# A change to a kernel

A Trainium2 kernel in Tile for eight cores. Each change is traced through the code before it is run; then its result is given, and at the end why.

## The inputs

From the reference program:

~~~python
kernel_name = 'mk_vit_tower_d1_tok_img512_r4_b00faf'
~~~

The reference program's inputs, by name, type and shape, before any split over the cores:

~~~text
x: bfloat16 [128, 2, 104, 104]
L0_tok_gamma: bfloat16 [10, 104, 104]
L0_tok_beta: bfloat16 [10, 104, 104]
L0_tok_W: bfloat16 [128, 10, 8, 8]
L0_tok_b: bfloat16 [128]
L0_attn_Wq: bfloat16 [128, 128]
L0_attn_bq: bfloat16 [128]
L0_attn_Wv: bfloat16 [128, 128]
L0_attn_bv: bfloat16 [128]
L0_attn_hyperplanes: bfloat16 [17, 5]
L0_ffn_ln1_g: bfloat16 [128]
L0_ffn_ln1_b: bfloat16 [128]
L0_ffn_Wq: bfloat16 [128, 128]
L0_ffn_bq: bfloat16 [128]
L0_ffn_Wk: bfloat16 [128, 128]
L0_ffn_bk: bfloat16 [128]
L0_ffn_Wv: bfloat16 [128, 128]
L0_ffn_bv: bfloat16 [128]
L0_ffn_Wo: bfloat16 [128, 128]
L0_ffn_bo: bfloat16 [128]
L0_ffn_gate_W: bfloat16 [128, 8]
L0_ffn_gate_b: bfloat16 [8]
L0_ffn_W1: bfloat16 [8, 128, 512]
L0_ffn_b1: bfloat16 [8, 512]
L0_ffn_W2: bfloat16 [8, 512, 128]
L0_ffn_b2: bfloat16 [8, 128]
~~~

## The kernel

This version passes the check below. Parts that the changes do not touch are left out, as marked.

~~~python
import math
import numpy as np
import concourse.bass as bass
import concourse.tile as tile
from concourse import mybir
A = mybir.ActivationFunctionType
ALU = mybir.AluOpType
AX = mybir.AxisListType
F32 = mybir.dt.float32
F16 = mybir.dt.float16
BF = mybir.dt.bfloat16
SQ128 = 1.0 / math.sqrt(128.0)
CNT = 10 * 104 * 104
GROUPS = ((0, 1), (2, 3), (4, 5), (6,), (7,))
NTS = {2: 18, 1: 14}
NT = 18
def input_shard_spec():
    return {"x": (("core_a", "core_b", "hbm"), None, None, None)}
def _consts():
    c16 = {}
    c16["ident"] = np.eye(128)
    ones = np.zeros((128, 128))
    ones[0] = 1
    c16["ones"] = ones
    m1 = np.eye(128)
    m1[127] = -1
    m1[:, 127] = 0
    c16["m1"] = m1
    c16["U"] = np.triu(np.ones((128, 128)), 1)
    c16["all1"] = np.ones((128, 128))
    c32, c32b = {}, {}
    p = np.arange(128)
    k4 = (p % 8) % 4
    wa, wc = (k4 == 0) * 1.0, (k4 == 3) * 1.0
    one = np.ones(128)
    c32["sw"] = np.stack([5 * one, -2 * one, -2 * wa, -2 * wc, wa, wc], 1)
    sel = np.zeros((128, 2, 104))
    for half in range(2):
        for b in range(8):
            for py in range(13):
                sel[(half * 8 + b) * 8:(half * 8 + b) * 8 + 8, half, py * 8 + b] = 1.0 / CNT
    c32["sel"] = sel.reshape(128, 208)
    bm = np.zeros((128, 8, 16))
    bm[p, p // 16] = 1
    c32b["bm"] = bm.reshape(128, 128)
    ev = ((p // 16) % 2 == 0) * 1.0
    c32b["par"] = np.stack([ev, 1 - ev], 1)
    c32b["tm"] = np.stack([(p >= 22) & (p < 63), (p >= 64) & (p < 106), p < 127], 1) * 1.0
    c32b["one"] = np.ones((128, 128))
    tv = c32b["tm"][:, 0] + c32b["tm"][:, 1]
    vm = np.stack([np.ones(128), tv, c32b["tm"][:, 2]] * 2, 1)
    c32b["vm"] = np.repeat(vm, 8, 1)
    c32b["neg"] = (vm - 1) * 8192.0
    c32b["slot"] = p[:, None] + 128.0 * np.arange(7)[None]
    c32b["tri"] = np.tile((64.0 * (np.arange(8)[None] < np.arange(8)[:, None])).reshape(1, 64), (128, 1))
    c32b["ktile"] = np.tile(np.repeat(64.0 * np.arange(NT), 8)[None], (128, 1))
    c32b["rev"] = np.tile(np.arange(8, 0, -1.0), (128, 6))
    return c16, c32, c32b
class K:
    pass
def kernel(tc, ins, outs):
    nc = tc.nc
    I = lambda n: ins["L0_" + n][tuple(slice(None) for _ in ins["L0_" + n].shape)]
    mm = nc.tensor.matmul
    V, S, P, T = nc.vector, nc.scalar, nc.gpsimd, nc.tensor
    import contextlib
    with contextlib.ExitStack() as es:
        cp = es.enter_context(tc.sbuf_pool(name="const", bufs=1))
        sp = es.enter_context(tc.sbuf_pool(name="work", bufs=2))
        ps = es.enter_context(tc.psum_pool(name="ps", bufs=2))
        def ps1(shape, dt, name):
            return ps.tile(shape, dt, name=name, tag="S", bufs=1)
        def psx(shape, dt, name):
            return ps.tile(shape, dt, name=name, tag="X", bufs=1)
        def pmm(shape, dt, name):
            return ps.tile(shape, dt, name=name, tag="mm", bufs=2)
        mh = cp.tile([128, 3], F32, name="mh")
        V.memset(mh[:], -0.5)
        def rpow(out, in_, eps, ex):
            P.tensor_scalar(out=out, in0=in_, scalar1=eps, scalar2=None, op0=ALU.add)
            P.tensor_tensor(out=out, in0=out, in1=ex, op=ALU.pow)
        c16, c32, c32b = _consts()
        def pack(d, np_dt, dt, nm):
            arr = np.concatenate([d[k] for k in d], 1).astype(np_dt)
            t = cp.tile([128, arr.shape[1]], dt, name=nm)
            nc.sync.dma_start(out=t[:], in_=nc.inline_tensor(np.ascontiguousarray(arr), name=nm + "_d")[:, :])
            o = 0
            r = {}
            for k in d:
                r[k] = (o, o + d[k].shape[1])
                o += d[k].shape[1]
            return lambda k, p0=0, p1=128: t[p0:p1, r[k][0]:r[k][1]]
        x = ins["x"]
        xg = sp.tile([128, 6032], BF, name="xg", tag="Pt", bufs=1)
        xs = xg[:, 0:2704]
        nc.sync.dma_start(out=xs, in_=x[:, :, :, :].rearrange("b c (k r) w -> (b c k) (r w)", r=26))
        xwt = sp.tile([128, 6912], BF, name="xwt", tag="stgC", bufs=1)
        xw = [xwt[0:104, 3328 * hf:3328 * hf + 3328].rearrange("p (c r w) -> p c r w", c=2, r=16) for hf in range(2)]
# ... lines 99 to 101 left out
        def load_x(hf):
            xv = x[8 * hf:8 * hf + 8, :, :, :]
            t = xwt[0:104, 3328 * hf:3328 * hf + 3328].rearrange("p (c r) -> p c r", c=2)
            for c in range(2):
                nc.sync.dma_start(out=t[8:96, c, :], in_=bass.AP(tensor=xv.tensor, offset=xv.offset + 10816 * c + 416, ap=[[832, 11], [21632, 8], [1, 1664]]))
            nc.sync.dma_start(out=xw[hf][0:8, :, 4:16, :], in_=xv[:, :, 0:12, :])
            nc.sync.dma_start(out=xw[hf][96:104, :, 0:12, :], in_=xv[:, :, 92:104, :])
        gbt = xg[0:65, 2704:6032].rearrange("p (a c r w) -> p a c r w", a=2, c=2, r=8)
        gb_raw = [gbt[:, 0], gbt[:, 1]]
        def load_gb(i, n):
            v = I(n)
            for c in range(2):
                nc.sync.dma_start(out=gb_raw[i][:, c].rearrange("p r w -> p (r w)"), in_=bass.AP(tensor=v.tensor, offset=v.offset + 10816 * c, ap=[[21632, 5], [832, 13], [1, 832]]))
        k16 = pack(c16, np.float16, F16, "k16")
        load_gb(0, "tok_gamma")
        load_x(0)
        k32a = pack(c32, np.float32, F32, "k32a")
        k32b = pack(c32b, np.float32, F32, "k32b")
        k32 = lambda k, *a: (k32a if k in c32 else k32b)(k, *a)
        cwr = cp.tile([128, 640], BF, name="cwr")
        nc.sync.dma_start(out=cwr[:], in_=I("tok_W").rearrange("e c r w -> e (c r w)"))
        load_gb(1, "tok_beta")
        W = {}
        for n in ("attn_Wq", "attn_Wv", "ffn_Wq", "ffn_Wk", "ffn_Wv", "ffn_Wo"):
            W[n] = cp.tile([128, 128], BF, name=n)
            nc.sync.dma_start(out=W[n][:], in_=I(n)[:, :])
        load_x(1)
        gw_w = cp.tile([128, 8], BF, name="gatew")
        nc.sync.dma_start(out=gw_w[:], in_=I("ffn_gate_W")[:, :])
        w1r = sp.tile([128, 8, 512], BF, name="w1r", tag="hid", bufs=1)
        wcat = cp.tile([128, 8, 1152], BF, name="wcat")
        RN = {}
        rows = cp.tile([1, 800], BF, name="rows")
        o = 0
        for n in ("tok_b", "attn_bv", "ffn_bo", "ffn_gate_b", "attn_bq", "ffn_bq", "ffn_bk"):
            ap = I(n)
            w = 8 if n == "ffn_gate_b" else 128
            RN[n] = (o, o + w)
            nc.sync.dma_start(out=rows[:, o:o + w], in_=ap.unsqueeze(0))
            o += w
        row = lambda n: rows[:, RN[n][0]:RN[n][1]]
        colb = cp.tile([128, 3], BF, name="colb")
        for i, n in enumerate(("ffn_ln1_g", "ffn_ln1_b", "ffn_bv")):
            nc.sync.dma_start(out=colb[:, i:i + 1], in_=I(n).unsqueeze(1))
        hyp = I("attn_hyperplanes")
        hy = cp.tile([128, 5], BF, name="hy")
        nc.sync.dma_start(out=hy[:], in_=bass.AP(tensor=hyp.tensor, offset=hyp.offset, ap=[[0, 8], [5, 16], [1, 5]]))
        hr = cp.tile([1, 5], BF, name="hr")
        nc.sync.dma_start(out=hr[:], in_=hyp[16:17, :])
        hbd = cp.tile([128, 8, 16], BF, name="hbd")
        V.memset(hbd[:], 0.0)
        V.tensor_tensor(out=hbd[:, :, 0:5], in0=k32("bm").rearrange("p (h y) -> p h y", h=8)[:, :, 0:5], in1=hy[:].unsqueeze(1).to_broadcast([128, 8, 5]), op=ALU.mult)
        hrow = cp.tile([1, 8, 16], BF, name="hrow")
        V.memset(hrow[:], 0.0)
        V.tensor_copy(hrow[:, :, 0:5], hr[:].unsqueeze(1).to_broadcast([1, 8, 5]))
        col = cp.tile([128, 3], F32, name="col")
        V.tensor_copy(col[:], colb[:])
        ident = k16("ident")
        identb = cp.tile([128, 128], BF, name="identb")
        V.tensor_copy(identb[:], ident)
        ones_row = k16("ones", 0, 1)
        sq = sp.tile([128, 2704], BF, name="sqs", tag="every", bufs=1)
        red = cp.tile([128, 2, 6], F32, name="red")
        xr = xs.rearrange("p (r w) -> p r w", w=104)
        qr = sq[:].rearrange("p (r w) -> p r w", w=104)
        def ecol(a):
            e = a[:, :, 0:4]
            return bass.AP(tensor=e.tensor, offset=e.offset, ap=[e.ap[0], e.ap[1], [100 * e.ap[2][0], 2], e.ap[2]])
        for n, f in enumerate((lambda a: a, ecol, lambda a: a[:, 0:4], lambda a: a[:, 22:26], lambda a: ecol(a[:, 0:4]), lambda a: ecol(a[:, 22:26]))):
            ii = f(xr)
            V.tensor_reduce(out=red[:, 0, n:n + 1], in_=ii, axis=AX.XYZ if len(ii.shape) == 4 else AX.XY, op=ALU.add)
            S.activation(f(qr), ii, A.Square, accum_out=red[:, 1, n:n + 1])
        wsum = cp.tile([128, 2], F32, name="wsum")
        V.tensor_tensor(out=red[:], in0=red[:], in1=k32("sw").unsqueeze(1).to_broadcast([128, 2, 6]), op=ALU.mult)
        V.tensor_reduce(out=wsum[:], in_=red[:], axis=AX.X, op=ALU.add)
        stp = pmm([104, 2, 2], F32, "stp")
        for hf in range(2):
            mm(stp[:, hf, :], lhsT=k32("sel")[:, 104 * hf:104 * hf + 104], rhs=wsum[:], start=True, stop=True)
        st = cp.tile([104, 2, 2], F32, name="st")
        V.tensor_copy(st[:], stp[:])
        imv = cp.tile([104, 3, 2], F32, name="imv")
        V.tensor_tensor(out=imv[:, 0, :], in0=st[:, :, 0], in1=st[:, :, 0], op=ALU.mult)
        V.tensor_tensor(out=imv[:, 0, :], in0=st[:, :, 1], in1=imv[:, 0, :], op=ALU.subtract)
        rpow(imv[:, 1, :], imv[:, 0, :], 1e-7, mh[0:104, 0:2])
        V.scalar_tensor_tensor(imv[:, 2, :], st[:, :, 0], -1.0, imv[:, 1, :], ALU.mult, ALU.mult)
        wt = cp.tile([128, 5, 128], BF, name="wt")
        pt = ps1([128, 5, 128], BF, "wtp")
        for s in range(5):
            T.transpose(pt[:, s, :], cwr[:, 128 * s:128 * s + 128], identb[:])
        S.copy(wt[:], pt[:])
        gT = cp.tile([128, 5, 13, 13], F16, name="gT")
        bT_ = cp.tile([128, 5, 170], BF, name="bT")
        V.memset(bT_[:, :, 169:170], 0.0)
        bT = bT_[:, :, 0:169].rearrange("k s (py px) -> k s py px", px=13)
        ar = sp.tile([128, 8832], F16, name="ar", tag="stgB", bufs=1)
# ... lines 197 to 204 left out
        gBt = sp.tile([128, 6912], F16, name="gBt", tag="stgA", bufs=1)
# ... lines 206 to 208 left out
        B1 = cp.tile([128, 3, 128], F32, name="B1")
# ... lines 210 to 217 left out
        bop = cp.tile([128, 128], F16, name="bop")
# ... lines 219 to 224 left out
        for n, bn in (("attn_Wq", "attn_bq"), ("ffn_Wq", "ffn_bq"), ("ffn_Wk", "ffn_bk")):
            t = cp.tile([128, 2, 2, 128], BF, name=n + "p")
            P.memset(t[:], 0.0)
            r = sp.tile([1, 2, 128], BF, name="rbp", tag="rbp")
# ... lines 229 to 237 left out
            bc = cp.tile([128, 2], F32, name=bn + "c")
# ... lines 239 to 243 left out
        thr = cp.tile([128, 1], F32, name="thr")
        V.tensor_scalar(out=thr[:], in0=pbb[:, 0:1], scalar1=-1.0, scalar2=None, op0=ALU.mult)
        bvt = cp.tile([128, 4, 128], F32, name="bvt")
# ... lines 247 to 250 left out
        nsq = cp.tile([128, 3, 8], F32, name="nsq")
        for i, (n, bn) in enumerate((("attn_Wq", "attn_bq"), ("ffn_Wq", "ffn_bq"), ("ffn_Wk", "ffn_bk"))):
            w2sq = sp.tile([128, 128], F32, name="w2sq", tag="w2sq")
            V.tensor_tensor(out=w2sq[:], in0=W[n][:], in1=W[n][:], op=ALU.mult)
            V.tensor_reduce(out=nsq[:, i], in_=w2sq[:].rearrange("p (h d) -> p h d", h=8), axis=AX.X, op=ALU.add)
            b2sq = sp.tile([1, 128], F32, name="b2sq", tag="b2sq")
            V.tensor_tensor(out=b2sq[:], in0=row(bn), in1=row(bn), op=ALU.mult)
            bs = sp.tile([1, 8], F32, name="bs", tag="bs")
# ... lines 259 to 262 left out
        nq = cp.tile([128, 3, 8], F32, name="nq")
        V.tensor_copy(nq[:], pn[:].rearrange("p (a h) -> p a h", a=3))
        V.tensor_tensor(out=nq[:, 1], in0=nq[:, 1], in1=nq[:, 2], op=ALU.add)
        nC = cp.tile([128, 2, 4], F32, name="nC")
# ... lines 267 to 270 left out
        for i in range(4):
            t = cp.tile([128, 4, 8, 17], F16, name=f"V{i}")
# ... lines 273 to 277 left out
        for i in range(4):
            t = cp.tile([128, 2, 3, 234], BF, name=f"E{i}")
# ... lines 280 to 283 left out
        hall = cp.tile([128, 8, 3, 128], F32, name="hall")
        yall = cp.tile([128, 8, 3, 128], BF, name="yall")
        Rall = cp.tile([128, 16, 24], F32, name="Rall")
        km7 = cp.tile([128, 1], F32, name="km7")
        V.memset(km7[:], -7.0)
        def tokenizer(hf):
            xn = ar[0:104, 0:3584].rearrange("p (c r w) -> p c r w", c=2, r=16)
            Y = ar[0:104, 3584:7168].rearrange("p (x u c r w) -> p x u c r w", x=14, u=2, c=2, r=8)
# ... lines 292 to 302 left out
            Pt = sp.tile([128, 5, 170, 8], F16, name="Pt", tag="Pt", bufs=1)
# ... lines 304 to 324 left out
        TL = lambda t, j: t[:, 106 * j:106 * j + 128]
        def lnstats(src):
            s6 = sp.tile([128, 3, 6], F32, name="s6", tag="s6")
            mv = sp.tile([128, 3, 2], F32, name="mv", tag="mv")
            for i in range(3):
                V.bn_stats(out=s6[:, i], in_=src[:, i])
            for i in range(3):
                V.bn_aggr(out=mv[:, i], in_=s6[:, i])
            rs = sp.tile([128, 3], F32, name="rs", tag="rs")
            rpow(rs[:], mv[:, :, 1], 1e-5, mh[:])
            return mv, rs
        def norm(eng, src, mv, rs, name):
            xn = sp.tile([128, 3, 128], F16, name=name, tag=name)
            for i in range(3):
                eng.tensor_scalar(out=xn[:, i], in0=src[:, i], scalar1=mv[:, i, 0:1], scalar2=rs[:, i:i + 1], op0=ALU.subtract, op1=ALU.mult)
            return xn
        def transp(xn, name, bufs=2, scale=None):
            pt = pmm([128, 340], F16, "ntp")
            for j in (1, 0, 2):
                T.transpose(TL(pt, j), xn[:, j], ident)
            xT = sp.tile([128, 340], F16, name=name, tag=name, bufs=bufs)
            if scale is None:
                V.tensor_copy(xT[:], pt[:])
            else:
                V.tensor_scalar(out=xT[:], in0=pt[:], scalar1=scale[0], scalar2=scale[1], op0=ALU.mult, op1=ALU.add)
            return xT
        def proj(n, bn, xT, name):
            pq = pmm([128, 2, 170], F32, "pq")
            for a in range(2):
                for b in range(2):
                    mm(pq[:, a], lhsT=Wp[n][:, a, b, :], rhs=xT[:, 170 * b:170 * b + 170], start=(b == 0), stop=(b == 1), skip_group_check=True)
            q = sp.tile([128, 2, 170], F16, name=name, tag=name)
            for a in range(2):
                S.activation(q[:, a], pq[:, a], A.Identity, bias=Bp[n][:, a:a + 1])
            return q
        def masked(q, name):
            t = sp.tile([128, 2, 384], F16, name=name, tag=name)
            for o0, c0, w, b in ((0, 0, 128, 0), (256, 42, 128, 1), (128, 106, 64, 0), (192, 0, 64, 1)):
                V.tensor_scalar(out=t[:, :, o0:o0 + w], in0=q[:, :, c0:c0 + w], scalar1=k32("par")[:, b:b + 1], scalar2=None, op0=ALU.mult)
            return t
# ... lines 365 to 378 left out
        def scores(*jobs):
            for s0, d0 in ((0, 0), (256, 169), (128, 338)):
                for dst, km, q, u in jobs:
                    for j in range(2):
                        g_ = 2 * (u % 2) + j
                        mm(dst[:, j, d0:d0 + 169], lhsT=km[32 * g_:32 * g_ + 32, u // 2, s0:s0 + 128], rhs=q[32 * g_:32 * g_ + 32, u // 2, 0:169], start=True, stop=True, skip_group_check=True, tile_position=(32 * g_, 0))
        def dotjob(r):
            st = prs[r // 4]
            d = psx([128, 2, 512], F32, "dot")
            return d, st.bm, st.bt, r % 4
        def same(d):
            smt = sp.tile([128, 2, 507], BF, name="sm", tag="sm")
            S.activation(smt[:], d[:, :, 0:507], A.Relu, bias=km7[:], scale=2.0)
            return smt
        def expo(sc, which, u, escale):
            E = Et[ecount[0] % 4]
            ecount[0] += 1
            S.activation(E[:, :, :, 0:169], sc[:, :, 0:507].rearrange("p j (s t) -> p j s t", s=3), A.Exp, bias=nC[:, which, u:u + 1], scale=escale)
            return E
        def av(po, E, u, v):
            for j in range(2):
                h = 2 * u + j
                f = E[:, j].rearrange("p s t -> p (s t)")
                for o, terms in ((0, ((0, 0), (468, 2))), (2, ((234 + 42, 1), (468 + 42, 3))), (1, ((106, 0), (234 - 64, 1), (468 + 106, 2), (468 - 64, 3)))):
                    for n, (c0, vs) in enumerate(terms):
                        mm(po[:, o, h, :], lhsT=f[:, c0:c0 + 128], rhs=v[:, vs, h, :], start=(n == 0), stop=(n == len(terms) - 1), skip_group_check=True)
        def divide(po, slot, dt, name):
            R = Rall[:, slot].rearrange("p (a h) -> p a h", a=3)
            V.reciprocal(R, po[:, :, :, 16])
            O = sp.tile([128, 3, 8, 16], dt, name=name, tag=name)
            V.tensor_tensor(out=O[:], in0=po[:, :, :, 0:16], in1=R.unsqueeze(3).to_broadcast([128, 3, 8, 16]), op=ALU.mult)
            return O[:].rearrange("p a h d -> p a (h d)")
        def ppo():
            return ps.tile([128, 3, 8, 17], F32, name="po", tag="po", bufs=2)
        class Pair:
            pass
        prs = [Pair() for _ in range(8)]
        def prep1(p):
            st = prs[p]
            h = hall[:, p]
            mv, rs = lnstats(h)
            yield
            xn = norm(P, h, mv, rs, "xn1")
            yield
            xT = transp(xn, "x1T")
            yield
            st.q = proj("attn_Wq", "attn_bq", xT, "q1")
            st.v1 = Vt[p % 2]
            vproj("attn_Wv", xT, True, st.v1)
            yield
            pbt = pmm([128, 340], F32, "pbt")
            mm(pbt[:], lhsT=hbd[:].rearrange("p h y -> p (h y)"), rhs=st.q[:].rearrange("p a t -> p (a t)"), start=True, stop=True)
            st.km = masked(st.q, "k1m")
            st.bt = sp.tile([128, 2, 170], F16, name="bt", tag="bt")
            V.tensor_scalar(out=st.bt[:].rearrange("p a t -> p (a t)"), in0=pbt[:], scalar1=thr[:], scalar2=0.5, op0=ALU.is_ge, op1=ALU.subtract)
            yield
            st.bm = masked(st.bt, "btm")
            yield
        def prep2(p):
            st = prs[p]
            h = hall[:, p]
            O = divide(st.po1, 2 * p, F32, "O1")
            yield
# ... lines 442 to 445 left out
            yield
            st.xT2 = transp(xn, "x2T", bufs=3)
            yield
            st.k2 = proj("ffn_Wk", "ffn_bk", st.xT2, "k2")
# ... lines 450 to 452 left out
            st.v2 = Vt[2 + p % 2]
            vproj("ffn_Wv", st.xT2, False, st.v2)
            yield
        def post2(p):
            st = prs[p]
            O = divide(st.po2, 2 * p + 1, F16, "O2")
            yield
            pt = pmm([128, 3, 128], F16, "otp")
            for i in range(3):
                T.transpose(pt[:, i], O[:, i], ident)
            OT = sp.tile([128, 3, 128], F16, name="OT", tag="OT")
            S.copy(OT[:], pt[:])
            yield
            pr2 = pmm([128, 3, 128], F32, "pr2")
            for j in range(3):
                mm(pr2[:, j], lhsT=TL(st.xT2, j), rhs=ident, start=True, stop=False, skip_group_check=True)
                mm(pr2[:, j], lhsT=ones_m, rhs=bop[:], start=False, stop=False, skip_group_check=True)
                mm(pr2[:, j], lhsT=OT[:, j], rhs=W["ffn_Wo"][:], start=False, stop=True, skip_group_check=True)
            mv, rs = lnstats(pr2)
            yield
            g_ = next(g for g in GROUPS if p in g)
            lead, off = prs[g_[0]], 3 * g_.index(p)
            if p == g_[0]:
                lead.Zg = sp.tile([128, 6, 128], F16, name="Zg", tag="Zg")
                lead.lg = sp.tile([128, 6, 8], F32, name="lg", tag="lg")
            z = lead.Zg[:, off:off + 3]
            for i in range(3):
                V.tensor_scalar(out=z[:, i], in0=pr2[:, i], scalar1=mv[:, i, 0:1], scalar2=rs[:, i:i + 1], op0=ALU.subtract, op1=ALU.mult)
            yield
            zT = transp(z, "zT")
            P.memset(z[:, :, 127:128], 1.0)
            pg = pmm([128, 3, 8], F32, "pg")
            for j in range(3):
                for k in range(2):
                    mm(pg[:, j], lhsT=TL(zT, j), rhs=gate_hl[:, k], start=(k == 0), stop=(k == 1), skip_group_check=True)
            V.tensor_tensor(out=lead.lg[:, off:off + 3], in0=pg[:], in1=gbB[:].unsqueeze(1).to_broadcast([128, 3, 8]), op=ALU.add)
            st.done = True
            yield
        ggw = cp.tile([128, 8], F32, name="ggw")
        V.tensor_scalar(out=ggw[:], in0=gw_w[:], scalar1=col[:, 0:1], scalar2=None, op0=ALU.mult)
        gate_hl = cp.tile([128, 2, 8], F16, name="gate_hl")
        V.tensor_copy(gate_hl[:, 0], ggw[:])
        V.tensor_tensor(out=gate_hl[:, 1], in0=ggw[:], in1=gate_hl[:, 0], op=ALU.subtract)
        pgb = pmm([128, 8], F32, "pgb")
        bcolB = cp.tile([128, 128], BF, name="bcolB")
        V.tensor_copy(bcolB[:], colb[:, 1:2].to_broadcast([128, 128]))
        mm(pgb[:], lhsT=bcolB[:], rhs=gw_w[:], start=True, stop=False)
        mm(pgb[:], lhsT=ones_row, rhs=row("ffn_gate_b"), start=False, stop=True)
        gbB = cp.tile([128, 8], F32, name="gbB")
        V.tensor_copy(gbB[:], pgb[:])
        AT = cp.tile([128, 128], BF, name="AT")
        V.tensor_scalar(out=AT[:], in0=k16("m1"), scalar1=col[:, 0:1], scalar2=None, op0=ALU.mult)
        V.tensor_copy(AT[:, 127:128], colb[:, 1:2])
        iota = cp.tile([128, 64 * NT], F16, name="iota")
        P.iota(iota[:], pattern=[[1, 64 * NT]], base=0, channel_multiplier=0, allow_small_or_imprecise_dtypes=True)
        e127 = cp.tile([1, 128], BF, name="e127")
        V.memset(e127[:], 0.0)
        V.memset(e127[:, 127:128], 1.0)
        b1r = sp.tile([1, 8, 512], BF, name="b1r", tag="every", bufs=1)
        def fold():
            P.memset(wcat[:, :, 1024:1152], 0.0)
            nc.gpsimd.dma_start(out=b1r[:], in_=I("ffn_b1").unsqueeze(0))
            nc.gpsimd.dma_start(out=w1r[:], in_=I("ffn_W1").rearrange("e d f -> d e f"))
            nc.gpsimd.dma_start(out=wcat[0:1, :, 1024:1152], in_=I("ffn_b2").unsqueeze(0))
            yield
            for e in range(8):
                nc.gpsimd.dma_start(out=wcat[:, e, 512:1024].rearrange("p (c d) -> p c d", c=4), in_=I("ffn_W2")[e].rearrange("(c p) d -> p c d", p=128))
            for e in range(8):
                pf = pmm([128, 512], F32, "pf")
                mm(pf[:], lhsT=AT[:], rhs=w1r[:, e], start=True, stop=False)
                mm(pf[:], lhsT=e127[:], rhs=b1r[:, e], start=False, stop=True)
                o = wcat[:, e, 0:512].bitcast(F16)
                if e % 2:
                    S.copy(o, pf[:])
                else:
                    V.tensor_copy(o, pf[:])
                yield
        def moe(gi):
            pairs = GROUPS[gi]
            nt = 3 * len(pairs)
            NT = NTS[len(pairs)]
            last = gi == len(GROUPS) - 1
            st = prs[pairs[0]]
            while not getattr(prs[pairs[-1]], "done", False):
                yield
            lg, Zg = st.lg[:, 0:nt], st.Zg
            sm = lambda n, *w: sp.tile([128, *w], F32, name=n, tag=n)
            c3 = lambda k, w: k32(k)[:, 0:nt * w]
            mx, gw, oh = sm("gmx", 6, 1)[:, 0:nt], sm("gw", 6)[:, 0:nt], sm("oh", 6, 8)[:, 0:nt]
            sx, ex = sm("gsx", 6, 1)[:, 0:nt], sm("ex", 6, 8)[:, 0:nt]
            f2 = lambda t: t.rearrange("p a b -> p (a b)")
            V.tensor_reduce(out=mx, in_=lg, axis=AX.X, op=ALU.max)
            V.tensor_tensor(out=lg, in0=lg, in1=mx.to_broadcast([128, nt, 8]), op=ALU.subtract)
            V.scalar_tensor_tensor(f2(oh), f2(lg), 0.0, c3("rev", 8), ALU.is_ge, ALU.mult)
            V.tensor_reduce(out=mx, in_=oh, axis=AX.X, op=ALU.max)
            V.tensor_tensor(out=oh, in0=oh, in1=mx.to_broadcast([128, nt, 8]), op=ALU.is_equal)
            oh16 = sp.tile([128, 6, 8], F16, name="oh16", tag="oh16")[:, 0:nt]
            V.tensor_tensor(out=f2(oh16), in0=f2(oh), in1=c3("vm", 8), op=ALU.mult)
            S.activation(ex, lg, A.Exp)
            pp = pmm([128, 7, 8], F32, "pp")
            mm(pp[:, 6], lhsT=k16("all1"), rhs=oh16[:, 0], start=True, stop=False, skip_group_check=True)
            for i in range(1, nt):
                mm(pp[:, 6], lhsT=k16("all1"), rhs=oh16[:, i], start=False, stop=(i == nt - 1), skip_group_check=True)
            mm(pp[:, 0:nt].rearrange("p a b -> p (a b)"), lhsT=k16("U"), rhs=f2(oh16), start=True, stop=False, skip_group_check=True)
            for i in range(nt - 1):
                mm(pp[:, i + 1:nt], lhsT=k16("all1"), rhs=oh16[:, i].unsqueeze(1).to_broadcast([128, nt - 1 - i, 8]), start=False, stop=(i == nt - 2), skip_group_check=True)
            tl, t8, bs, cum = sm("tl", 8), sm("t8", 8, 8), sm("base", 8), sm("cum", 8)
            V.tensor_scalar(out=tl[:], in0=pp[:, 6], scalar1=1.0 / 64, scalar2=0.4921875, op0=ALU.mult, op1=ALU.add)
            V.tensor_scalar(out=tl[:], in0=tl[:], scalar1=8388608.0, scalar2=8388608.0, op0=ALU.add, op1=ALU.subtract)
            V.tensor_tensor(out=t8[:], in0=tl[:].unsqueeze(1).to_broadcast([128, 8, 8]), in1=k32("tri").rearrange("p (a b) -> p a b", a=8), op=ALU.mult)
            V.tensor_reduce(out=bs[:], in_=t8[:], axis=AX.X, op=ALU.add)
            V.scalar_tensor_tensor(cum[:], tl[:], 64.0, bs[:], ALU.mult, ALU.add)
            eid = sp.tile([1, NT, 8], F32, name="eid", tag="eid")
            eidf, eidi = sp.tile([1, NT], F32, name="eidf", tag="eidf"), sp.tile([1, NT], mybir.dt.int32, name="eidi", tag="eidi")
            V.tensor_tensor(out=eid[:], in0=k32("ktile", 0, 1)[:, 0:8 * NT].rearrange("p (a b) -> p a b", a=NT), in1=cum[0:1].unsqueeze(1).to_broadcast([1, NT, 8]), op=ALU.is_ge)
            V.tensor_reduce(out=eidf[:], in_=eid[:], axis=AX.X, op=ALU.add)
            V.tensor_scalar(out=eidi[:], in0=eidf[:], scalar1=7.0, scalar2=None, op0=ALU.min)
            stg = []
            for c in range(3):
                stg.append(sp.tile([128, 6, 1152], BF, name=f"stg{c}", tag=("stgA", "stgB", "stgC")[c], bufs=1))
            for c in range(0, NT, 6):
                n = min(6, NT - c)
                _, evs = nc.values_load_multi_w_load_instructions(eidi[0:1, c:c + n], engines=[mybir.EngineType.SP], min_val=0, max_val=7, skip_runtime_bounds_check_because="computed as min(count, 7) of non-negative counts")
                for k in range(c, c + n):
                    nc.sync.dma_start(out=stg[k // 6][:, k % 6:k % 6 + 1, :], in_=wcat[:, bass.ds(evs[k - c], 1), :])
            while late:
                late.pop(0)()
            yield
            pos, posi = sm("pos", 6)[:, 0:nt], sp.tile([128, 6], mybir.dt.int32, name="posi", tag="posi")[:, 0:nt]
            pr_ = sm("prk", 6, 8)[:, 0:nt]
            V.tensor_tensor(out=pr_, in0=pp[:, 0:nt], in1=bs[:].unsqueeze(1).to_broadcast([128, nt, 8]), op=ALU.add)
            V.tensor_tensor(out=pr_, in0=pr_, in1=oh16, op=ALU.mult)
            V.tensor_reduce(out=pos, in_=pr_, axis=AX.X, op=ALU.add)
            if last:
                pB = pmm([128, 384], F32, "pB")
                for i in range(nt):
                    dg = sp.tile([128, 128], F16, name="dg", tag="dg")
                    V.tensor_scalar(out=dg[:], in0=ident, scalar1=pos[:, i:i + 1], scalar2=None, op0=ALU.mult)
                    mm(pB[:, 128 * i:128 * i + 128], lhsT=k16("all1"), rhs=dg[:], start=True, stop=True, skip_group_check=True)
            else:
                V.tensor_copy(posi, pos)
            posn = sm("posn", 6)[:, 0:nt]
            V.tensor_tensor(out=posn, in0=pos, in1=c3("neg", 1), op=ALU.add)
            yield
            Pmt = sp.tile([128, 6912], F16, name="Pm", tag="Pt", bufs=1)
            Pm = Pmt[:, 0:nt * 64 * NT].rearrange("p (i s) -> p i s", i=nt)
            for i in range(nt):
                V.tensor_scalar(out=Pm[:, i], in0=iota[:, 0:64 * NT], scalar1=posn[:, i:i + 1], scalar2=None, op0=ALU.is_equal)
                if i == 2 and nt == 6:
                    yield
            V.tensor_reduce(out=sx, in_=ex, axis=AX.X, op=ALU.add)
            V.reciprocal(gw, sx.rearrange("p a b -> p (a b)"))
            yield
            us = sp.tile([128, 1152], F16, name="us", tag="us", bufs=1)
            w = 384 if NT == 18 else 448
            for c in range(64 * NT // w):
                pu = pmm([128, 512], F32, "pu")
                for i in range(nt):
                    mm(pu[:, 0:w], lhsT=Zg[:, i], rhs=Pm[:, i, w * c:w * c + w], start=(i == 0), stop=(i == nt - 1))
                S.copy(us[:, w * c:w * c + w], pu[:, 0:w])
                yield
            if last:
                posB = Pmt[:, 2688:3072]
                S.copy(posB, pB[:])
                PT = Pmt[:, 3072:5760].rearrange("p (k s) -> p k s", k=7)
                for k in range(7):
                    V.tensor_scalar(out=PT[:, k], in0=posB, scalar1=k32("slot")[:, k:k + 1], scalar2=None, op0=ALU.is_equal)
            else:
                for _ in range(4):
                    yield
            ys = sp.tile([128, 9, 128], F16, name="ys", tag="ys", bufs=1)
            hid = sp.tile([128, 9, 2, 4, 64], F16, name="hid", tag="hid", bufs=1)
            ms = tc.manual_schedule(engines={mybir.EngineType.Activation})
            ms.__enter__()
            hpb = tc.high_priority(offset=800)
            hpb.__enter__()
            for k in range(0, NT, 2):
                ph = pmm([128, 2, 4, 64], F32, "ph")
                for t in range(2):
                    for c in range(4):
                        mm(ph[:, t, c], lhsT=stg[(k + t) // 6][:, (k + t) % 6, 128 * c:128 * c + 128].bitcast(F16), rhs=us[:, 64 * (k + t):64 * (k + t) + 64], start=True, stop=True, skip_group_check=True)
                S.activation(hid[:, k // 2], ph[:], A.Gelu_apprx_tanh)
            hpb.__exit__(None, None, None)
            ms.__exit__(None, None, None)
            yield
            for k in range(0, NT, 2):
                if k % 8 == 0:
                    py_ = pmm([128, 4, 128], F32, "py")
                for c in range(5):
                    for t in range(2):
                        w = stg[(k + t) // 6][:, (k + t) % 6, 512 + 128 * c:640 + 128 * c]
                        l = hid[:, k // 2, t, c, :] if c < 4 else k16("ones")[:, 0:64]
                        mm(py_[64 * t:64 * t + 64, (k // 2) % 4, :], lhsT=l, rhs=w, start=(c == 0), stop=(c == 4), skip_group_check=True)
                if k % 8 == 6 or k == NT - 2:
                    k0 = k // 8 * 4
                    V.tensor_copy(ys[:, k0:k // 2 + 1], py_[:, 0:k // 2 + 1 - k0])
                    if not last:
                        yield
            if last:
                yt = pmm([128, 3, 128], F32, "yt2")
                for i in range(nt):
                    for k in range(7):
                        mm(yt[:, i], lhsT=PT[:, k, 128 * i:128 * i + 128], rhs=ys[:, k], start=(k == 0), stop=(k == 6), skip_group_check=True)
            else:
                nc.sync.dma_start(out=ydr[gi][:, :].rearrange("(k p) d -> p k d", p=128), in_=ys[:, 0:NT // 2])
                yt = sp.tile([128, 6, 128], F16, name="yt", tag="yt", bufs=1)
                for i in range(nt):
                    P.indirect_dma_start(yt[:, i], None, ydr[gi][:, :], bass.IndirectOffsetOnAxis(ap=posi[:, i:i + 1], axis=0))
            yield
            for i in range(nt):
                p = pairs[i // 3]
                V.scalar_tensor_tensor(yall[:, p, i % 3], yt[:, i], gw[:, i:i + 1], hall[:, p, i % 3], ALU.mult, ALU.add)
            gather(pairs)
        ydr = [nc.dram_tensor(f"ydr{i}", [64 * NTS[len(g)], 128], F16) for i, g in enumerate(GROUPS)]
        ov = outs[0][:, :, :].rearrange("(r q b) t e -> r q (b t) e", r=8, b=2)
        late = []
        tail = Pair()
        def gather(pairs):
            if len(pairs) == 2 or not hasattr(tail, "t"):
                every = sp.tile([128, 8, 2, 3, 128], BF, name="every", tag="every", bufs=1)
            if len(pairs) == 1:
                if not hasattr(tail, "t"):
                    tail.t, tail.n = every, 0
                dst = tail.t[:, :, tail.n:tail.n + 1]
                tail.n += 1
            else:
                dst = every[:]
            n = len(pairs)
            with tc.collective(replica_groups=[list(range(8))], shared_outs=[dst], sems=1) as cc:
                (recv,) = cc.sems
                cc.remote_dma_broadcast_einops(dst.rearrange("p r q j e -> p r (q j e)"), yall[:, pairs[0]:pairs[0] + n].rearrange("p a i e -> p (a i e)"), remote_sem=recv, repeat="R p f -> S p R f")
                cc.wait_inc(recv, 16, acquire=[dst])
            def store():
                for q, p in enumerate(pairs):
                    for j, p0, p1, t0 in ((0, 0, 128, 0), (1, 22, 63, 128), (1, 64, 106, 169), (2, 0, 127, 211)):
                        nc.sync.dma_start(out=ov[:, p, t0:t0 + p1 - p0, :].rearrange("r p e -> p r e"), in_=dst[p0:p1, :, q, j, :])
            late.append(store)
        LAG = 8
        active = []
        front = []
        def add(it):
            active.append(it)
            return it
        def step(n=1):
            for _ in range(n):
                for it in list(active):
                    with tc.high_priority(offset=150) if it in front else contextlib.nullcontext():
                        try:
                            next(it)
                        except StopIteration:
                            active.remove(it)
        def run(it):
            with tc.high_priority(offset=150):
                for _ in it:
                    pass
            if it in active:
                active.remove(it)
# ... lines 710 to 713 left out
        def flush():
            for which, p, u, E in pend:
                st = prs[p]
                if u == 0:
                    setattr(st, which, ppo())
                av(getattr(st, which), E, u, st.v1 if which == "po1" else st.v2)
            pend.clear()
        d0 = dotjob(0)
        scores(d0)
        sm_next = same(d0[0])
        for r in range(4 * 8 + LAG):
            p1, u1 = divmod(r, 4)
            p2, u2 = divmod(r - LAG, 4)
            if r == 0:
                gens["t"] = add(tokenizer(1))
            if u1 == 0 and p1 + 1 < 8:
                if p1 + 1 == 4:
                    run(gens["t"])
                gens[1, p1 + 1] = add(prep1(p1 + 1))
                front.append(gens[1, p1 + 1])
            if p1 < 8 and u1 == 0 and p1 > 0:
                run(gens[1, p1])
            if 0 <= p2 < 8 and u2 == 0:
                run(gens[2, p2])
            new = []
            hp = tc.high_priority(offset=250)
            hp.__enter__()
            if p1 < 8:
                st = prs[p1]
                sc = ps1([128, 2, 512], F32, "sc1")
                jobs = [(sc, st.km, st.q, u1)]
                if r + 1 < 32:
# ... lines 746 to 748 left out
                scores(*jobs)
                V.scalar_tensor_tensor(sc[:, :, 0:507], sm_next[:], 30.0, sc[:, :, 0:507], ALU.add, ALU.mult)
                if r + 1 < 32:
                    sm_next = same(jobs[1][0])
            if 0 <= p2 < 8:
                st2 = prs[p2]
                sc2 = psx([128, 2, 512], F32, "sc2")
                scores((sc2, st2.km2, st2.q2, u2))
                new.append(("po2", p2, u2, expo(sc2, 1, u2, 0.25)))
            if p1 < 8:
                new.append(("po1", p1, u1, expo(sc, 0, u1, SQ128)))
            hp.__exit__(None, None, None)
            flush()
            if u1 == 0 and 1 <= p1 <= 8:
                gens[2, p1 - 1] = add(prep2(p1 - 1))
                front.append(gens[2, p1 - 1])
            if u2 == 0 and 1 <= p2:
                gens[3, p2 - 1] = add(post2(p2 - 1))
                for gi, g in enumerate(GROUPS):
                    if g[-1] == p2 - 1:
                        add(moe(gi))
            step(2)
            if r == 6:
                add(fold())
            pend.extend(new)
        flush()
        gens[3, 7] = add(post2(7))
        add(moe(len(GROUPS) - 1))
        while active:
            step(1)
        while late:
            late.pop(0)()
~~~

## The check

Each version is built for the chip and then run in the instruction-level simulator with its race detector on. The run must end, and the outputs must be finite and agree with the reference within bounds. A version can fail by a data race, a semaphore race, a deadlock, NaN or inf, wrong values, a read of memory that it has not written, or a refusal by the build. The simulator fills memory that was never written with NaN and refuses most reads of bytes that still belong to an earlier tile. Tile gives a tile its slot at its first write; tiles of one tag take their slots in the order in which the code first writes them, while other ready work may be reordered; a deadlock over slots is found when the kernel is built. The race detector takes semaphore waits and drains, with what follows from them, as order. Queue order serves between TensorE's matmuls and transposes, except in the row-tile case below; on another engine it does not order a compute instruction's write after an earlier compute instruction's read, whatever the distance. It also counts as data races, when nothing orders them, two engines on one PSUM bank and 32-partition quadrant, reads included; two matmuls from different row tiles of one tiling mode into one bank and quadrant; and two Pool instructions in which different Q7 cores both read or both write the same 16 partitions, the cores being counted from each operand's start partition. A wait on an engine's compute instruction covers its earlier compute instructions. Most reads of SBUF or PSUM bytes last written under another tensor's name are refused, padding included.

## Change 1, to the kernel above

~~~diff
--- before.py
+++ after.py
@@ -12,7 +12,7 @@
 SQ128 = 1.0 / math.sqrt(128.0)
 CNT = 10 * 104 * 104
 GROUPS = ((0, 1), (2, 3), (4, 5), (6,), (7,))
-NTS = {2: 18, 1: 14}
+SORTED = 3
 NT = 18
 def input_shard_spec():
     return {"x": (("core_a", "core_b", "hbm"), None, None, None)}
@@ -51,7 +51,6 @@
     vm = np.stack([np.ones(128), tv, c32b["tm"][:, 2]] * 2, 1)
     c32b["vm"] = np.repeat(vm, 8, 1)
     c32b["neg"] = (vm - 1) * 8192.0
-    c32b["slot"] = p[:, None] + 128.0 * np.arange(7)[None]
     c32b["tri"] = np.tile((64.0 * (np.arange(8)[None] < np.arange(8)[:, None])).reshape(1, 64), (128, 1))
     c32b["ktile"] = np.tile(np.repeat(64.0 * np.arange(NT), 8)[None], (128, 1))
     c32b["rev"] = np.tile(np.arange(8, 0, -1.0), (128, 6))
@@ -529,11 +528,9 @@
                 yield
         def moe(gi):
             pairs = GROUPS[gi]
-            nt = 3 * len(pairs)
-            NT = NTS[len(pairs)]
-            last = gi == len(GROUPS) - 1
+            nt = 6
             st = prs[pairs[0]]
-            while not getattr(prs[pairs[-1]], "done", False):
+            while not getattr(prs[pairs[-1]], "done", False) or gi not in turn:
                 yield
             lg, Zg = st.lg[:, 0:nt], st.Zg
             sm = lambda n, *w: sp.tile([128, *w], F32, name=n, tag=n)
@@ -583,14 +580,7 @@
             V.tensor_tensor(out=pr_, in0=pp[:, 0:nt], in1=bs[:].unsqueeze(1).to_broadcast([128, nt, 8]), op=ALU.add)
             V.tensor_tensor(out=pr_, in0=pr_, in1=oh16, op=ALU.mult)
             V.tensor_reduce(out=pos, in_=pr_, axis=AX.X, op=ALU.add)
-            if last:
-                pB = pmm([128, 384], F32, "pB")
-                for i in range(nt):
-                    dg = sp.tile([128, 128], F16, name="dg", tag="dg")
-                    V.tensor_scalar(out=dg[:], in0=ident, scalar1=pos[:, i:i + 1], scalar2=None, op0=ALU.mult)
-                    mm(pB[:, 128 * i:128 * i + 128], lhsT=k16("all1"), rhs=dg[:], start=True, stop=True, skip_group_check=True)
-            else:
-                V.tensor_copy(posi, pos)
+            V.tensor_scalar(out=posi, in0=pos, scalar1=64.0 * NT - 1, scalar2=None, op0=ALU.min)
             posn = sm("posn", 6)[:, 0:nt]
             V.tensor_tensor(out=posn, in0=pos, in1=c3("neg", 1), op=ALU.add)
             yield
@@ -598,28 +588,21 @@
             Pm = Pmt[:, 0:nt * 64 * NT].rearrange("p (i s) -> p i s", i=nt)
             for i in range(nt):
                 V.tensor_scalar(out=Pm[:, i], in0=iota[:, 0:64 * NT], scalar1=posn[:, i:i + 1], scalar2=None, op0=ALU.is_equal)
-                if i == 2 and nt == 6:
+                if i == 2:
                     yield
             V.tensor_reduce(out=sx, in_=ex, axis=AX.X, op=ALU.add)
             V.reciprocal(gw, sx.rearrange("p a b -> p (a b)"))
             yield
             us = sp.tile([128, 1152], F16, name="us", tag="us", bufs=1)
-            w = 384 if NT == 18 else 448
+            w = 384
             for c in range(64 * NT // w):
                 pu = pmm([128, 512], F32, "pu")
                 for i in range(nt):
                     mm(pu[:, 0:w], lhsT=Zg[:, i], rhs=Pm[:, i, w * c:w * c + w], start=(i == 0), stop=(i == nt - 1))
                 S.copy(us[:, w * c:w * c + w], pu[:, 0:w])
                 yield
-            if last:
-                posB = Pmt[:, 2688:3072]
-                S.copy(posB, pB[:])
-                PT = Pmt[:, 3072:5760].rearrange("p (k s) -> p k s", k=7)
-                for k in range(7):
-                    V.tensor_scalar(out=PT[:, k], in0=posB, scalar1=k32("slot")[:, k:k + 1], scalar2=None, op0=ALU.is_equal)
-            else:
-                for _ in range(4):
-                    yield
+            for _ in range(4):
+                yield
             ys = sp.tile([128, 9, 128], F16, name="ys", tag="ys", bufs=1)
             hid = sp.tile([128, 9, 2, 4, 64], F16, name="hid", tag="hid", bufs=1)
             ms = tc.manual_schedule(engines={mybir.EngineType.Activation})
@@ -646,24 +629,62 @@
                 if k % 8 == 6 or k == NT - 2:
                     k0 = k // 8 * 4
                     V.tensor_copy(ys[:, k0:k // 2 + 1], py_[:, 0:k // 2 + 1 - k0])
-                    if not last:
-                        yield
-            if last:
-                yt = pmm([128, 3, 128], F32, "yt2")
-                for i in range(nt):
-                    for k in range(7):
-                        mm(yt[:, i], lhsT=PT[:, k, 128 * i:128 * i + 128], rhs=ys[:, k], start=(k == 0), stop=(k == 6), skip_group_check=True)
-            else:
-                nc.sync.dma_start(out=ydr[gi][:, :].rearrange("(k p) d -> p k d", p=128), in_=ys[:, 0:NT // 2])
-                yt = sp.tile([128, 6, 128], F16, name="yt", tag="yt", bufs=1)
-                for i in range(nt):
-                    P.indirect_dma_start(yt[:, i], None, ydr[gi][:, :], bass.IndirectOffsetOnAxis(ap=posi[:, i:i + 1], axis=0))
+                    if k == NT - 2:
+                        turn.add(gi + 1)
+                    yield
+            nc.sync.dma_start(out=ydr[gi][:, :].rearrange("(k p) d -> p k d", p=128), in_=ys[:, 0:NT // 2])
+            yt = sp.tile([128, 6, 128], F16, name="yt", tag="yt", bufs=1)
+            for i in range(nt):
+                P.indirect_dma_start(yt[:, i], None, ydr[gi][:, :], bass.IndirectOffsetOnAxis(ap=posi[:, i:i + 1], axis=0))
             yield
             for i in range(nt):
                 p = pairs[i // 3]
                 V.scalar_tensor_tensor(yall[:, p, i % 3], yt[:, i], gw[:, i:i + 1], hall[:, p, i % 3], ALU.mult, ALU.add)
             gather(pairs)
-        ydr = [nc.dram_tensor(f"ydr{i}", [64 * NTS[len(g)], 128], F16) for i, g in enumerate(GROUPS)]
+        turn = {0}
+        def dense(gi):
+            (p,) = GROUPS[gi]
+            st = prs[p]
+            while not getattr(st, "done", False) or gi not in turn:
+                yield
+            lg, z = st.lg[:, 0:3], st.Zg[:, 0:3]
+            zT = transp(z, "x1T")
+            hid = sp.tile([128, 2, 4, 340], F16, name="hidd", tag="hid", bufs=1)
+            def w1(e):
+                for c in range(0, 4, 2):
+                    ph = (psx if c == 2 and gi == len(GROUPS) - 1 else ps1)([128, 2, 512], F32, "phd")
+                    for k in range(2):
+                        mm(ph[:, k, 0:338], lhsT=wcat[:, e, 128 * (c + k):128 * (c + k) + 128].bitcast(F16), rhs=zT[:, 0:338], start=True, stop=True, skip_group_check=True)
+                    S.activation(hid[:, e % 2, c:c + 2, 0:338], ph[:, :, 0:338], A.Gelu_apprx_tanh)
+            sm = lambda n, *w: sp.tile([128, *w], F32, name=n, tag=n)
+            mx, gw, oh = sm("gmx", 6, 1)[:, 0:3], sm("gw", 6)[:, 0:3], sm("oh", 6, 8)[:, 0:3]
+            sx, ex = sm("gsx", 6, 1)[:, 0:3], sm("ex", 6, 8)[:, 0:3]
+            f2 = lambda t: t.rearrange("p a b -> p (a b)")
+            V.tensor_reduce(out=mx, in_=lg, axis=AX.X, op=ALU.max)
+            V.tensor_tensor(out=lg, in0=lg, in1=mx.to_broadcast([128, 3, 8]), op=ALU.subtract)
+            S.activation(ex, lg, A.Exp)
+            w1(0)
+            V.scalar_tensor_tensor(f2(oh), f2(lg), 0.0, k32("rev")[:, 0:24], ALU.is_ge, ALU.mult)
+            V.tensor_reduce(out=mx, in_=oh, axis=AX.X, op=ALU.max)
+            V.tensor_tensor(out=oh, in0=oh, in1=mx.to_broadcast([128, 3, 8]), op=ALU.is_equal)
+            V.tensor_reduce(out=sx, in_=ex, axis=AX.X, op=ALU.add)
+            V.reciprocal(gw, f2(sx))
+            V.tensor_tensor(out=oh, in0=oh, in1=gw.unsqueeze(2).to_broadcast([128, 3, 8]), op=ALU.mult)
+            yield
+            for e in range(8):
+                if e < 7:
+                    w1(e + 1)
+                pw = pmm([128, 3, 128], F32, "pw")
+                for i in range(3):
+                    for c in range(5):
+                        l = TL(hid[:, e % 2, c], i) if c < 4 else k16("ones")[:, 0:128]
+                        mm(pw[:, i], lhsT=l, rhs=wcat[:, e, 512 + 128 * c:640 + 128 * c], start=(c == 0), stop=(c == 4), skip_group_check=True)
+                for i in range(3):
+                    V.scalar_tensor_tensor(yall[:, p, i] if e == 7 else hall[:, p, i], pw[:, i], oh[:, i, e:e + 1], hall[:, p, i], ALU.mult, ALU.add)
+                yield
+            turn.add(gi + 1)
+            gather((p,))
+        ydr = [nc.dram_tensor(f"ydr{i}", [64 * NT, 128], F16) for i in range(SORTED)]
         ov = outs[0][:, :, :].rearrange("(r q b) t e -> r q (b t) e", r=8, b=2)
         late = []
         tail = Pair()
@@ -766,14 +787,14 @@
                 gens[3, p2 - 1] = add(post2(p2 - 1))
                 for gi, g in enumerate(GROUPS):
                     if g[-1] == p2 - 1:
-                        add(moe(gi))
+                        add((moe if gi < SORTED else dense)(gi))
             step(2)
             if r == 6:
                 add(fold())
             pend.extend(new)
         flush()
         gens[3, 7] = add(post2(7))
-        add(moe(len(GROUPS) - 1))
+        add(dense(len(GROUPS) - 1))
         while active:
             step(1)
         while late:
~~~

### Trace

**1. The hunks.**
- `NTS` goes and `SORTED = 3` comes. `NT = 18` stays global.
- The constant `slot` (7 columns of k32b) goes. `pack` recomputes its offsets.
- `moe`: `nt = 6`, and the wait gains `gi not in turn`.
- `posi` is always written, capped at 1151. `pB`, `posB` and `PT` go.
- `w = 384`. The four yields are unconditional.
- The `yt2` branch goes. The DRAM round trip through `ydr[gi]` is the only path, and `turn.add(gi + 1)` follows the last `ys` copy.
- New `dense(gi)` for pairs 6 and 7: tags x1T, hid, S, X, mm and the small gate tags. It writes hall and yall.
- `ydr` has three tensors of 1152 rows.
- The two `add` sites choose `dense` for gi 3 and 4.

**2. Removed names.** Is anything still read that is no longer made? `slot` was read only by the removed `PT` loop, `pB` and `posB` only by removed lines, `last` only in removed branches. Groups 0 to 2 hold two pairs each, so `nt = 6` and 18 tiles match what they had. `ydr[gi]` is indexed 0 to 2 and has three entries. `[64 * NT, 128]` is 1152 rows, and `ys` holds 9 × 128 = 1152. Nothing dangles.

**3. `posi`.** `V.tensor_scalar(out=posi, in0=pos, scalar1=64.0 * NT - 1, scalar2=None, op0=ALU.min)` reads fp32 and writes int32, both in SBUF, the same form as the printed `eidi` line. Masked tokens have an all-zero `oh16` row, so pos is 0 for them. Indices stay in 0..1151.

**4. `turn`.** Can the generators starve? `turn = {0}` is bound before any generator is stepped. moe(0) adds 1 at k = 16, moe(1) adds 2, moe(2) adds 3, dense(3) adds 4 after its loop. Each is reached without needing a later turn, so `while active` ends.

**5. PSUM in `dense`.** `phd` is `[128, 2, 512]` F32, two banks, the size of sc1 and sc2. Each matmul writes 338 columns in one bank, below 512. The two products of a pair sit in separate banks. `pw` is 384 fp32 = 1536 bytes, one bank. The groups i = 0, 1, 2 in it follow one another, each with five matmuls, so a later start does not fall inside an unfinished group. As the Trainium skill's PSUM page states, such a start clears written-bits over the bank but not data, so finished sums stay. sc1 is made only for p1 < 8, and pair 6 finishes its post2 after that, so tag S is free for `phd` by then.

**6. Operands of `dense`.** zT is F16 `[128, 340]`. The W1 part of wcat is bitcast to F16, as `fold` wrote it. The second matmul pairs F16 hid with BF wcat, as moe does. `k16("ones")[:, 0:128]` has ones in row 0, and wcat row 0 of columns 1024:1152 holds b2. Row 127 of zT comes from z before or after the memset to 1.0? post2 memsets `z[:, :, 127:128]` and then sets `done`, and dense transposes after `done`, so the bias row is 1.

**7. Slot order of tag every.** The `late` list is emptied inside `moe` and at the end only. moe(2)'s store is therefore emitted after dense(3) and dense(4) have written the tail tile, which shares the single `every` slot. Does that close a cycle? The tail's first write needs the release of moe(2)'s tile, which needs that store. The store needs only moe(2)'s own broadcast. It is ready work that may be scheduled ahead of the blocked tail write, and `late.pop(0)` has it first among the stores. No printed dependency leads from the tail to it, so no cycle follows from the printed lines, though this leans on reordering.

**8. Tag hid.** moe(2)'s last read of hid precedes `turn.add(3)`, so dense(3)'s `hidd` comes after it in code order. `hidd` takes 2 × 4 × 340 × 2 = 5440 bytes of a slot where moe's hid covered 9216. So the bytes hold moe's gelu results until `hidd` overwrites them.

**9. Width of hid.** Does every column that is read get written? The only writer is `S.activation(hid[:, e % 2, c:c + 2, 0:338], ph[:, :, 0:338], A.Gelu_apprx_tanh)`, which covers columns 0 to 337 of each 340-wide row. The reader is `TL(hid[:, e % 2, c], i)` with `TL = lambda t, j: t[:, 106 * j:106 * j + 128]`.
- i = 0 reads 0..127.
- i = 1 reads 106..233.
- i = 2 reads 212..339.

Columns 338 and 339 are read at e = 0, c = 0, i = 2, and no line writes them. The allocation is fresh and there is no memset. Later experts reuse the halves by `e % 2`, again writing only 0:338.

**10. Is column 338 padding?** The store takes tile 2 rows 0..126 to tokens 211..337, so row 126, column 338, is the last token. Column 169 is the pad between the halves. The 338 tokens therefore span columns 0..338. The gap holds a live token as well as the pad 339, and the read would give wrong numbers even where it were allowed.

**11. What the simulator does with it.** For e = 0, c = 0, columns 338 and 339 lie at bytes 676..679 of the slot, within moe(2)'s hid. They were last written under that earlier tile's name. A matmul whose lhsT includes them is a read of bytes still belonging to an earlier tile, which is refused. This holds on every schedule, since no instruction could write them.

**12. Remaining accumulation.** `V.scalar_tensor_tensor` over e reads hall in place, and at e = 7 writes yall. `oh` is one-hot times gw, so the sum is right apart from step 9. The shapes `[128, 128]` with `oh[:, i, e:e + 1]` fp32 are legal.

**13. Weighing.** The unwritten columns of `hidd` are certain on every schedule and are met at dense(3)'s first expert. The deferred store on tag every is the only rival, a possible deadlock at build, and the printed dependencies do not close it into a cycle. The forecast is a refused read of stale bytes in the third tile's matmul.

Verdict before the run: it reads memory that it has not written, or goes out of bounds (chance of passing: 4 in 100).

### Result

The version read memory that it had not written, or went out of bounds.

~~~text
concourse.bass_interp.WorkerFailure: Worker process crashed during simulation: 1 (exit code 1), 3 (exit code 1), 4 (exit code 1), 5 (exit code 1), 6 (exit code 1), 7 (exit code 1), 8 (exit code 1)
Worker 1 raised RuntimeError: Attempt to read data for sbuf tensor hidd_4996 (id: 392) accessed memory that's potentially conflicting with
- hid_4775 (line 607, id: 388)
(The other workers' errors are in this exception's `raised`, and on stderr.)
~~~

## Trying a fix

Steps 9 and 11 found this. hidd_4996 is the tile of dense, and hid_4775 from line 607 is the earlier hid tile of the same slot. Columns 338 and 339 need values from both the W1 matmul and the Gelu, since TL reads 128 columns from 212.

~~~diff
--- before.py
+++ after.py
@@ -655,6 +655,6 @@
                     ph = (psx if c == 2 and gi == len(GROUPS) - 1 else ps1)([128, 2, 512], F32, "phd")
                     for k in range(2):
-                        mm(ph[:, k, 0:338], lhsT=wcat[:, e, 128 * (c + k):128 * (c + k) + 128].bitcast(F16), rhs=zT[:, 0:338], start=True, stop=True, skip_group_check=True)
-                    S.activation(hid[:, e % 2, c:c + 2, 0:338], ph[:, :, 0:338], A.Gelu_apprx_tanh)
+                        mm(ph[:, k, 0:340], lhsT=wcat[:, e, 128 * (c + k):128 * (c + k) + 128].bitcast(F16), rhs=zT[:, 0:340], start=True, stop=True, skip_group_check=True)
+                    S.activation(hid[:, e % 2, c:c + 2, 0:340], ph[:, :, 0:340], A.Gelu_apprx_tanh)
             sm = lambda n, *w: sp.tile([128, *w], F32, name=n, tag=n)
             mx, gw, oh = sm("gmx", 6, 1)[:, 0:3], sm("gw", 6)[:, 0:3], sm("oh", 6, 8)[:, 0:3]
~~~

The three transposes and the copy in transp fill all 340 columns of zT, so the matmul and the Gelu now write every column that TL reads. 340 fp32 take 1360 bytes of a 2048-byte bank, and no tile grows. The build already accepted the deferred store on tag every. A fault hidden behind the crash, in the collectives or in the values of dense, remains the main risk. Chance of passing: 88 in 100.

The patched version passed the check.

The run confirms that, with the matmul and the Gelu widened to 340 columns, all eight cores finish with values within bounds; the patched version was not run on a chip. The patch cures the fault: both missing columns get computed values. It gives up no overlap and no part of the change. `hidd` has no other writer to mend. The risk that the forecast named in the collectives and in the values of `dense` did not appear.

## Why change 1 failed

The deciding rule, that most reads of bytes last written under another tensor's name are refused, padding included, comes from the check's text. Before the change, `moe` filled `hid[:, k // 2]` whole for every k that the second matmul reads, so no column lacked a writer. By the code alone, a chip would compute token 337 from stale activations, a wrong output (not run).

The trace in hindsight. The forecast was right. Step 9 decided it, by setting the written width 0:338 against the reads of 212..339; step 10 showed that column 338 is live. Recounted: 106 × 2 + 127 = 339; 2 × 4 × 340 × 2 = 5440 bytes; 9 × 2 × 4 × 64 × 2 = 9216; 338 × 2 = 676. Steps 9 and 10 hold.

Step 7 rested on a guess about reordering for the late store on tag `every`. The build reached simulation, and the patched version keeps those lines and passes, so that doubt is settled: no deadlock. Step 2, in saying that nothing else reads the removed names, leaned on left-out lines, and the build that reached simulation settles that too.

To carry over. When a new producer writes fewer columns than its tile is wide, compare its end with the highest column of every later slice, here 106 × 2 + 127, and check from the store whether the missing columns are live data.
